# A change to a kernel

A Trainium2 kernel in raw Bass. Each change is traced through the code before it is run; then its result is given, and at the end why.

## The inputs

From the reference program:

~~~python
kernel_name = 'mk_xattn_ffn_d2_seqx_r8_ca89b7'
~~~

The reference program's inputs, by name, type and shape:

~~~text
x: float32 [64, 128, 128]
fside_BxSxS_0: float32 [64, 128, 128]
ctx_1024: float32 [64, 120, 128]
L0_xattn_Wq: float32 [128, 128]
L0_xattn_bq: float32 [128]
L0_xattn_Wk: float32 [128, 128]
L0_xattn_bk: float32 [128]
L0_xattn_Wv: float32 [128, 128]
L0_xattn_bv: float32 [128]
L0_xattn_Wp: float32 [128, 128]
L0_xattn_bp: float32 [128]
L0_ffn_wqkv: float32 [24, 128]
L0_ffn_w1: float32 [8, 704, 128]
L0_ffn_w2: float32 [8, 128, 352]
L1_xattn_W_q: float32 [128, 128]
L1_xattn_b_q: float32 [128]
L1_xattn_W_k: float32 [128, 128]
L1_xattn_b_k: float32 [128]
L1_xattn_W_v: float32 [128, 128]
L1_xattn_b_v: float32 [128]
L1_xattn_W_o: float32 [128, 128]
L1_xattn_b_o: float32 [128]
L1_ffn_Wg: float32 [8, 128]
L1_ffn_bg: float32 [8]
L1_ffn_W1: float32 [8, 64, 128]
L1_ffn_W2: float32 [8, 128, 64]
~~~

## The kernel

This version passes the check below. Parts that the changes do not touch are left out, as marked.

~~~python
import concourse.bass as bass
from concourse import mybir
from contextlib import ExitStack, contextmanager
import numpy as np
F32 = mybir.dt.float32
BF16 = mybir.dt.bfloat16
I32 = mybir.dt.int32
ACT = mybir.ActivationFunctionType
ALU = mybir.AluOpType
AX = mybir.AxisListType
B, S, D = 64, 128, 128
H, DH = 16, 8
SC = 120
E = 8
GB = 4
NG = B // GB
EPS = 1e-5
FIRST_STEP = -4
LOOP0 = 4
ONE_ONE = 0x3F803F80
NPART = 3
ROW_STEP = 5
# ... lines 23 to 28 stand in the diff
STACK_ROWS = SHIFT_ROW + 2
HALF = H // 2
PAIRS = H // 2
V_PAIR = 3 * (DH + 1)
V_COLUMNS = PAIRS * V_PAIR + DH + 1
def value_columns(v, quarter):
    at = (quarter + 1) * (DH + 1)
    return v[:, :, 0:PAIRS * V_PAIR].rearrange("s b (i c) -> s b i c", c=V_PAIR)[:, :, :, at:at + DH]
def pairs_of(t):
# ... lines 38 to 41 left out
    def sem(name):
        held.append(nc.alloc_semaphore(tag + name))
        return held[-1]
# ... lines 45 to 71 left out
def attention_layer(nc, x_in, x_out, side_t_in, ctx_in, ctx_t_in, layer, consts, route, stacks, second, expert_w=None,
                    head=None):
    first = layer == 0
# ... lines 75 to 77 left out
    NK = sum(KEYS)
    HPB = 2 if first else 4
    MT_PER_B = H // HPB
    MT_PER_U = MT_PER_B // 2
# ... lines 82 to 84 left out
    q_scr = nc.dram_tensor(tag + "q_rows", (2, 2, NPART, NPART, DH, H, 2, S), BF16, kind="Internal").ap()
    k_scr = nc.dram_tensor(tag + "k_rows", (2, 2, NPART, DH, H, 2, NK), BF16, kind="Internal").ap()
# ... lines 87 to 139 left out
        if not first and job[2] in ("KP", "VP") and 0 < (g + job_group(*job)).n + (job[2] == "VP") <= STORED - (job[2] == "KP"):
# ... lines 141 to 157 left out
    with ExitStack() as c:
        sb = lambda name, shape, dt=F32: c.enter_context(nc.sbuf_tensor(tag + name, shape, dt))
        pb = lambda name, shape, dt=F32: c.enter_context(nc.psum_tensor(tag + name, shape, dt))
        sem = c.enter_context(phase_semaphores(nc, tag))
# ... lines 162 to 175 left out
        q_parts = sb("q_parts_sb", [D, NPART, GB, S], BF16)
        k_parts = sb("k_parts_sb", [D, NPART, GB, NK], BF16)
        q_st, k_st = two(lambda p: stacks.of_queries(p)), two(lambda p: stacks.of_keys(p, NK))
        v_t = [two(lambda p: sb(f"v{t}_{p}", [KEYS[t], GB, V_COLUMNS])) for t in range(NT)]
        p_t = [two(lambda p: sb(f"p{t}_{p}", [KEYS[t], HALF * S])) for t in range(NT)]
# ... lines 181 to 183 left out
        neg_max = sb("neg_max", [S, GB, H])
        m_parts = two(lambda p: sb(f"m_parts{p}", [S, 2, H, 2], BF16))
        mT = two(lambda p: sb(f"mT{p}", [4 * H, S], BF16))
        o_sb = sb("o_sb", [D, 4 * S])
        rden = sb("rden", [S, 2, 4, 4])
        att = sb("att", [S, GB, H, DH])
        attT = sb("attT", [D, GB * S])
        out_t = two(lambda p: sb(f"out{p}", [S, GB, D]))
        NSC, NMX = 3, 2
        ps_sc = [pb(f"ps_sc{i}", [S, 4 * S]) for i in range(NSC)]
        ps_mx = [pb(f"ps_mx{i}", [S, 512]) for i in range(NMX)]
        ps_o = pb("ps_o", [D, 512])
        misc_banks = two(lambda p: pb(f"misc{p}", [D, 512]))
        x_loaded = two(lambda p: sem(f"x_loaded{p}"))
        src_loaded = [sem(f"src_loaded{i}") for i in range(NS)]
        if first:
# ... lines 200 to 205 stand in the diff
        q_written = [sem(f"q_written{pr}") for pr in range(2)]
        st_loaded = [[sem(f"st_loaded{p}{pr}") for pr in range(2)] for p in range(2)]
        shift_loaded = [[sem(f"shift_loaded{p}{k}") for k in range(2)] for p in range(2)]
        aggregated, rstd_ready, normed = sem("aggregated"), sem("rstd_ready"), sem("normed")
        stats_ready, eps_added = sem("stats_ready"), sem("eps_added")
        misc_filled, misc_emptied = sem("misc_filled"), two(lambda p: sem(f"misc_emptied{p}"))
        q_split, k_split, v_ctx_ready = sem("q_split"), sem("k_split"), sem("v_ctx_ready")
        if not first:
            k_cast, v_formed = sem("k_cast"), sem("v_formed")
        res_ready, split_step = sem("res_ready"), sem("split_step")
        q_cleared, first_split, steps = sem("q_cleared"), sem("first_split"), [0]
        passed = sem("passed")
        stack_filled = two(lambda p: sem(f"stack_filled{p}"))
# ... lines 219 to 226 left out
        mx_no = lambda g, b, k: (g.n * GB + b) * MT_PER_B + k
# ... lines 228 to 246 left out
        def _(sp):
# ... lines 248 to 260 left out
            def load_src(gl):
                q = gl.n % NS
                old = gl + -NS
                if stored_values(old):
                    wait(sp, misc_filled, job_done(old, "SV", old.n))
                else:
                    wait(sp, misc_filled, job_done(old, "VP"))
                sp.dma_start(srcT[q][:], (side_t_in if first else ctx_t_in)[gl.n]).then_inc(src_loaded[q], 16)
            def load_expert_weights():
                sp.wait_ge(max_filled, NG * GB * MT_PER_B)
# ... lines 271 to 273 left out
            def zero_spare_rows():
                for k in range(E):
                    sp.dma_start(route.xs[SPARE + k * S:SPARE + (k + 1) * S], route.zeros[:, k]).then_inc(route.zeroed, 16)
            def zero_second(gz):
                sp.dma_start(second[gz.n], route.zeros[:, 0:GB, 0:D]).then_inc(route.zeroed, 16)
            def zero_end_rows():
                sp.wait_ge(route.ends_ready, 1)
                for e in range(E):
                    row = sp.value_load(route.end_row[0:1, e:e + 1], min_val=e * REGION, max_val=e * REGION + TOKENS)
                    sp.dma_start(route.xs[bass.ds(row, S)], route.zeros[:, e]).then_inc(route.zeroed, 16)
            def step(g):
                p, g1, g2, g3, g4, gm = g.par, g + 1, g + 2, g + 3, g + 4, g + -1
                if first and g.n == 1:
                    zero_spare_rows()
                if first and g.n == NG:
                    load_expert_weights()
                if not first and g.n == NG - 2:
                    head.load(sp, stored)
                if not first and g.n == NG:
                    for k in range(HEAD_GROUPS):
# ... lines 294 to 299 stand in the diff
                    zero_second(g)
                def free(pr):
                    if g.exists:
# ... lines 303 to 308 stand in the diff
                    for pr in range(2):
                        scratch_free(gw + -2, pr)
                        sp.dma_start(k_scr[gw.par, pr].rearrange("c d h b s -> (d h) c (b s)"),
                                     k_parts[:, :, 2 * pr:2 * pr + 2].rearrange("r c b s -> r c (b s)")).then_inc(k_written, 16)
                def write_q(pr):
                    for k in range(NPART):
                        sp.dma_start(q_scr[p, pr, :, k].rearrange("a d h b s -> (d h) a (b s)"),
                                     q_parts[:, :, 2 * pr:2 * pr + 2].rearrange("r a b s -> r a (b s)")).then_inc(q_written[pr], 16)
                def load_k(pr):
                    for a in range(NPART):
                        sp.dma_start(k_st[p][a:TERM_TOP:ROW_STEP, pr].rearrange("r h b s -> r (h b s)"),
                                     k_scr[p, pr].rearrange("c d h b s -> (c d) (h b s)")).then_inc(st_loaded[p][pr], 16)
                def load_q(pr):
                    wait_apart(sp, q_written[pr], (g2.n + 1) * 16 * NPART, passed)
# ... lines 323 to 335 stand in the diff
                            store(gm)
                        wait_apart(sp, q_split, g2.n + 1, passed)
# ... lines 338 to 344 stand in the diff
                            load_k(0)
                            load_k(1)
                        wait(sp, q_split, g2.n + 1)
                        scratch_free(g, 0)
                        write_q(0)
                        if g.exists:
                            scratch_free(g, 1)
                            write_q(1)
                            free(0)
# ... lines 354 to 360 stand in the diff
                        load_q(1)
                if gm.exists and not (KP_FIRST and g2.exists):
                    store(gm)
                g_next = g4 if first else g + 5
                if g_next.exists:
                    if not first and g_next.n == 1:
# ... lines 367 to 373 stand in the diff
                        for k in range(NS):
                            load_src(g4 + k)
                    if g3.n == 0:
                        load_src(g3 + 4)
                        load_src(g3 + 5)
                    if g4.exists and g4.n >= STORED:
                        load_src(g4)
                    if g3.exists:
                        write_k(g3)
                    if g3.n == 0:
                        load_src(g3 + 6)
                        load_src(g3 + 7)
                if g2.exists:
                    free(1)
                    if first or g.exists:
                        load_k(1)
                        load_q(1)
# ... lines 391 to 396 left out
        def _(pool):
            def split(sources, parts, done, links):
                r, n0 = rem[:, :, 0:parts.shape[-1]], 0
                for src in sources:
                    n1 = n0 + src.shape[-1]
                    last = nc.gpsimd.tensor_tensor(r[:, :, n0:n1], src, parts[:, 0, :, n0:n1], ALU.subtract)
                    n0 = n1
                last.then_inc(split_step, 1)
                wait_apart(pool, split_step, links + 1, passed)
                nc.gpsimd.tensor_copy(parts[:, 1], r).then_inc(split_step, 1)
                wait_apart(pool, split_step, links + 2, passed)
                nc.gpsimd.tensor_tensor(parts[:, 2], r, parts[:, 1], ALU.subtract).then_inc(done, 1)
# ... lines 409 to 414 stand in the diff
                pool.wait_ge(x_loaded[g4.par], (g4.pair + 1) * 16)
                pool.dma_start(x_t[g4.n % NX][:], second[g4.n], accum_op=ALU.add).then_inc(routed_added[g4.par], 16)
            def step(g):
                g1, g2, g3 = g + 1, g + 2, g + 3
                later = g2.exists and g2.n > 0
                if first:
                    if later:
                        wait_apart(pool, q_split, g2.n, passed)
                        emptied(pool, g2, "KP")
                        pool.wait_ge(ctx_cast, g2.n + 1)
                        split([kf[:], ctx_T[g2.par][:]], k_parts, k_split, (g2.n - 1) * 4)
                    if g3.exists:
                        wait_apart(pool, aggregated, g3.n + 1, passed)
# ... lines 428 to 433 stand in the diff
                        for quarter in range(2):
                            last = nc.gpsimd.tensor_copy(value_columns(v_t[1][g1.par], quarter),
                                                         pairs_of(ctx_t[g1.par][:])[:, :, quarter])
                        last.then_inc(v_ctx_ready, 1)
                    if later:
                        emptied(pool, g2, "QP")
                        wait_apart(pool, k_split, g2.n + (1 if KP_FIRST else 0), passed)
                        split([qf[:]], q_parts, q_split, (g2.n - 1) * 4 + (2 if KP_FIRST else 0))
                    if g.exists:
                        pool.wait_ge(normed, g.n + 1)
# ... lines 444 to 448 left out
                    if (g + -1).exists and g.n < NG:
                        rt.normalise(pool, nc.gpsimd, g + -1)
                        rt.copy_rows(pool, nc.gpsimd, g + -1)
                    if g3.exists:
                        pool.wait_ge(rstd_ready, g3.n + 1)
                        wait(pool, misc_filled, job_done(g2, "XT"))
                    if g3.exists and g3.n > 0:
                        for b in range(GB):
# ... lines 457 to 462 stand in the diff
                else:
                    def deviation():
                        wait(pool, aggregated, g3.n + 1)
                        nc.gpsimd.tensor_scalar(rstd[:], mv[:, :, 1], EPS, None, ALU.add).then_inc(eps_added, 1)
                        wait(pool, eps_added, g3.n + 1)
                        nc.gpsimd.tensor_tensor(rstd[:], rstd[:], half_neg[:], ALU.pow).then_inc(rstd_ready, 1)
                    if g3.n == 0:
                        deviation()
                    if later:
                        emptied(pool, g2, "QP")
                        wait(pool, k_split, g2.n + 1)
                        split([qf[:]], q_parts, q_split, (g2.n - 1) * 4 + 2)
                    add_second(g + 4)
                    if g.n == -4:
                        fill_rest(1)
# ... lines 478 to 483 left out
                        split([kf_store[g3.n - 1] if stored_keys(g3) else kf[:]], k_parts, k_split, (g3.n - 1) * 4)
                    if g3.exists and g3.n > 0:
                        deviation()
                    if g.exists:
                        pool.wait_ge(normed, g.n + 1)
                        r = x_t[g.n % NX]
                        nc.gpsimd.tensor_tensor(r[:], r[:], bo_bc[:].unsqueeze(1).to_broadcast([S, GB, D]),
                                                ALU.add).then_inc(res_ready, 1)
# ... lines 492 to 498 stand in the diff
                rt.scattering_done(pool)
            else:
                head.deviation(pool, 0)
                head.deviation(pool, 1)
                head.form_gates(pool, 0)
                head.deviation(pool, 2)
                head.form_gates(pool, 1)
        @block.scalar
        def _(act):
            def evac(g, k, job):
# ... lines 509 to 514 left out
                if name == "QP":
                    wait(act, q_split, gj.n)
                    for pr in range(2):
                        wait(act, q_written[pr], gj.n * 16 * NPART)
                    for dst in (qf[:], q_parts[:, 0]):
                        ins = nc.scalar.activation(dst, by_batch(S), ACT.Identity, bias=bq, scale=float(DH) ** -0.5)
                elif name == "KP":
# ... lines 522 to 525 left out
                elif name == "SK":
                    ins = nc.scalar.activation(kf_store[b - 1], by_batch(n0), ACT.Identity, bias=bk, scale=1.0)
                elif name == "SV":
                    ins = nc.scalar.copy(v_store[b][0:n0], misc[0:n0, :].rearrange("s (b c) -> s b c", b=GB))
                elif name == "MT":
                    pr = b // 2
                    if (gj + -1).exists:
                        act.wait_ge(shift_loaded[(gj + -1).par][pr], ((gj + -1).pair + 1) * 32)
                    ins = nc.scalar.copy(mT[pr][:], misc[0:4 * H, 0:S // 2].bitcast(BF16))
                elif name == "XT":
                    ins = nc.scalar.copy(xnT[:], misc[:])
                elif name == "AT":
                    ins = nc.scalar.copy(attT[:], misc[:])
                elif name in ("RX", "RQ", "RC"):
                    ins = rt.take(act, gj, name, misc)
                elif name == "FX":
                    ins = nc.scalar.copy(head.xnT[b][:], by_batch(S))
                elif name == "FG":
                    ins = nc.scalar.copy(head.gateT[b][:], misc[0:E * GB, 0:S])
                ins.then_inc(bank_emptied, 1)
            def send_shifts(gj, pr):
                emptied(act, gj, "MT", 2 * pr)
                for r in range(2):
                    act.dma_start(q_st[gj.par][SHIFT_ROW + r:SHIFT_ROW + r + 1, pr],
                                  mT[pr][r * 2 * H:(r + 1) * 2 * H, :]).then_inc(shift_loaded[gj.par][pr], 16)
            def cast_stored_keys(g3):
                emptied(act, g3, "SK", g3.n)
                wait(act, k_split, g3.n)
                wait(act, k_written, g3.n * 32)
                nc.scalar.copy(k_parts[:, 0], kf_store[g3.n - 1]).then_inc(k_cast, 1)
            def cast_context(g2):
                act.wait_ge(ctx_T_loaded[g2.par], (g2.pair + 1) * 16)
# ... lines 558 to 563 stand in the diff
                act.wait_ge(sc_filled, n + 1)
                if i == 0:
                    wait(act, pv_done, g.n * UPS + u - 1)
                nc.scalar.activation(p_t[t][u % 2][:, quarter * 4 * S:(quarter + 1) * 4 * S], ps_sc[n % NSC][0:KEYS[t], :],
                                     ACT.Exp).then_inc(sc_read, 1)
            def step(g):
                for u in range(UPS):
                    for what, place in UNIT:
                        if what == "scores" and g.exists:
# ... lines 573 to 582 left out
                            rt.exponents(act, g + -2)
                        if first and (u, place) == (4, 0) and (g + -2).exists:
                            rt.gap_exponent(act, g + -2)
                        if (u, place) == ((1, 2) if first else (2, 0)) and g.exists:
                            send_shifts(g, 1)
                        if (u, place) == (5, 1) and (g + 1).exists:
                            send_shifts(g + 1, 0)
                    gp, up = prev_unit(g, u)
                    if u % 4 == 0 and gp.exists:
# ... lines 592 to 597 stand in the diff
            for p in range(2):
                for t in range(NT):
                    columns = v_t[t][p][:, :, 0:PAIRS * V_PAIR].rearrange("s b (i a d) -> s b i a d", a=3, d=DH + 1)
                    nc.vector.memset(columns[:, :, :, 0], 0.0)
                    nc.vector.memset(v_t[t][p][:, :, PAIRS * V_PAIR:], 0.0)
                    for a in range(1, 3):
                        nc.vector.memset(columns[:, :, :, a, DH], 1.0)
            nc.vector.memset(ps_o[:], 0.0).then_inc(o_read, 1)
            def clear_rest(p):
                nc.vector.memset(q_st[p][:].rearrange("r t h b s -> r (t h b s)").bitcast(I32), 0).then_inc(q_cleared, 1)
# ... lines 608 to 614 stand in the diff
            def evac(g, k, job):
                _, _, name, b = job
                gj = g + job_group(*job)
                dve.wait_ge(misc_filled, job_no(g, k) + 1)
                misc, bank_emptied = misc_banks[job_no(g, k) % 2], misc_emptied[job_no(g, k) % 2]
                if name == "XT":
                    nc.vector.tensor_copy(xnT[:], misc[:]).then_inc(bank_emptied, 1)
                elif name == "VP":
# ... lines 623 to 631 left out
                elif name == "OB":
# ... lines 633 to 645 left out
                elif name == "AT":
                    nc.vector.tensor_copy(attT[:], misc[:]).then_inc(bank_emptied, 1)
                elif name == "FL":
# ... lines 649 to 651 left out
                elif name == "OP":
# ... lines 653 to 665 left out
            def statistics(g3, part):
# ... lines 667 to 675 left out
                else:
                    wait_apart(dve, stats_ready, (g3.n + 1) * GB, passed)
                    if first:
                        wait(dve, normed, g3.n)
# ... lines 680 to 682 left out
            def normalise(g3, part):
# ... lines 684 to 689 left out
                if part == 1:
                    last.then_inc(normed, 1)
# ... lines 692 to 702 left out
            def shift_parts(g1, pr):
                dve.wait_ge(max_read, mx_no(g1, 2 * pr + 1, MT_PER_B - 1) + 1)
                wait(dve, misc_filled, job_done(g1 + -1, "MT", 2 * pr))
                mp, m = m_parts[pr], neg_max[:, 2 * pr:2 * pr + 2].rearrange("q i h -> q h i")
                nc.vector.tensor_copy(mp[:, 0], m).then_inc(m_first, 1)
                dve.wait_ge(m_first, g1.n * 2 + pr + 1)
                nc.vector.tensor_tensor(mp[:, 1], m, mp[:, 0], ALU.subtract).then_inc(m_ready, 1)
            def split_first(sources, parts, done):
                r, n0 = rem[:, :, 0:parts.shape[-1]], 0
                for src in sources:
                    n1 = n0 + src.shape[-1]
# ... lines 714 to 732 left out
                split_first([kf[:]], k_parts, k_split)
            def between(g, u, k):
                if (u, k) in INPUT_STAGES and (g + 3).exists:
                    stage, part = INPUT_STAGES[u, k]
                    stage(g + 3, part)
                if first and (u, k) in ROUTE_STAGES:
                    behind, stage, part = ROUTE_STAGES[u, k]
                    if (g + -behind).exists:
# ... lines 741 to 749 stand in the diff
                    for what, i in UNIT:
                        if what == "job":
                            if (u, i) == (0, 0) and stored_values(g):
                                form_values(g)
                            for k, j in jobs_at(g, u, i, ON_DVE):
                                evac(g, k, j)
                            if first and (g.n, u, i) == (-3, 2, 0):
                                normalise(g + 3, 0)
                                normalise(g + 3, 1)
                        elif what == "max":
# ... lines 760 to 790 left out
        def _(pe):
            mm = nc.tensor.matmul
            def fill(g, k, job):
# ... lines 794 to 801 left out
                if name == "XT":
                    pe.wait_ge(normed, gj.n + 1)
                    for j in range(GB):
                        last = nc.tensor.transpose(misc[:, j * S:(j + 1) * S], xn[:, j], ident[:])
                elif name == "QP":
                    emptied(pe, gj, "XT")
                    last = mm(misc[:], wq[:], xnT[:], start=True, stop=True)
                elif name in ("KP", "SK"):
# ... lines 810 to 812 left out
                elif name in ("VP", "SV"):
# ... lines 814 to 818 left out
                elif name == "MT":
                    pe.wait_ge(m_ready, gj.n * 2 + b // 2 + 1)
                    last = nc.tensor.transpose(misc[0:4 * H, 0:S // 2].bitcast(BF16), m_parts[b // 2][:].rearrange("q r h i -> q (r h i)"), ident_bf[:])
                elif name == "OB":
# ... lines 823 to 825 left out
                elif name == "AT":
# ... lines 827 to 829 left out
                elif name == "OP":
# ... lines 831 to 833 left out
                elif name == "FX":
                    pe.wait_ge(head.normed, b + 1)
                    for j in range(GB):
                        last = nc.tensor.transpose(misc[:, j * S:(j + 1) * S], head.xn[:, j], ident[:])
                elif name == "FL":
                    pe.wait_ge(head.loaded, 16 * 4)
# ... lines 840 to 842 left out
                elif name == "FG":
# ... lines 844 to 846 left out
            def scores(g, u, i):
# ... lines 848 to 851 left out
                    pe.wait_ge(shift_loaded[p][b // 2], (g.pair + 1) * 32)
                wait(pe, sc_read, n - NSC + 1)
                k0 = sum(KEYS[:t])
                for j in range(4):
                    h = hf * HALF + quarter * 4 + j
                    last = mm(ps_sc[n % NSC][0:KEYS[t], j * S:(j + 1) * S], k_st[p][:, b // 2, h, b % 2, k0:k0 + KEYS[t]],
                              q_st[p][:, b // 2, h, b % 2], start=True, stop=True)
                last.then_inc(sc_filled, 1)
# ... lines 860 to 866 stand in the diff
                    h = k * HPB + j
                    last = mm(ps_mx[i % NMX][:, j * NK:(j + 1) * NK], q_st[p][0:TERM_TOP, b // 2, h, b % 2],
                              k_st[p][0:TERM_TOP, b // 2, h, b % 2], start=True, stop=True)
                last.then_inc(max_filled, 1)
            def weighted_values(g, u, quarter):
                b, hf, p = u // 2, u % 2, g.par
                if u == 0 and quarter == 0:
                    if stored_values(g):
# ... lines 875 to 892 left out
            def step(g):
                g1 = g + 1
                for u in range(UPS):
                    gp, up = prev_unit(g, u)
                    for what, i in UNIT:
# ... lines 898 to 900 left out
                        elif what == "scores" and g.exists:
                            scores(g, u, i)
                        elif what == "max" and g1.exists:
                            max_tile(g1, u // 2, (u % 2) * MT_PER_U + i)
                        elif what == "values" and gp.exists:
# ... lines 906 to 909 left out
def diagonal(nc, pool, t, cleared, done):
    nc.gpsimd.memset(t[:], 0.0).then_inc(cleared, 1)
    pool.wait_ge(cleared, 1)
    nc.gpsimd.affine_select(out=t[:], in_=t[:], compare_op=ALU.not_equal, fill=1.0, base=0,
                            pattern=[[-1, t.shape[-1]]], channel_multiplier=1).then_inc(done, 1)
def constants(nc, c, w_attn, b_attn, b_rows, wqkv_t, route):
    sb = lambda name, shape, dt=F32: c.enter_context(nc.sbuf_tensor("C_" + name, shape, dt))
    ident, ident_bf, half_neg = sb("ident", [128, 128]), sb("ident_bf", [128, 128], BF16), sb("half_neg", [S, GB])
    w, bias, bias_bc = sb("w", [D, 8, D]), sb("bias", [D, 4]), sb("bias_bc", [S, 4, D])
    route.ident, route.half_neg = ident, half_neg
    route.before, route.ones, route.wT = sb("before", [128, 128], BF16), sb("ones", [128, 128], BF16), sb("wT", [D, 3 * E])
    with ExitStack() as p:
        sem = p.enter_context(phase_semaphores(nc, "C_"))
# ... lines 923 to 931 left out
        def _(pool):
# ... lines 933 to 951 left out
            done(nc.gpsimd.memset(route.zeros[:], 0.0))
            done(nc.gpsimd.iota(route.zeros[:, :, D + 1].bitcast(I32), pattern=[[S, E]], base=TOKENS * TOP,
# ... lines 954 to 963 left out
TOKENS = B * S
F = 352
TOP = 2
REGION = TOKENS + S
# ... lines 968 to 975 left out
class Router:
    def __init__(self, nc, c, route, sem, out_t, passed, emptied):
        self.nc, self.route = nc, route
        self.out_t, self.passed, self.emptied = out_t, passed, emptied
        sb = lambda name, shape, dt=F32: c.enter_context(nc.sbuf_tensor("R_" + name, shape, dt))
# ... lines 981 to 995 left out
        (self.stats_ready, self.aggregated, self.eps_added, self.rstd_ready, self.normed, self.shifted, self.exp_ready,
         self.gap_ready, self.e2_ready, self.hits_ready, self.slot_ready, self.order, self.copied) = (sem("R_" + n) for n in (
             "stats_ready", "aggregated", "eps_added", "rstd_ready", "normed", "shifted", "exp_ready", "gap_ready",
# ... lines 999 to 1006 left out
    def statistics(self, dve, g, part):
# ... lines 1008 to 1013 left out
        else:
            wait_apart(dve, self.stats_ready, (g.n + 1) * GB, self.passed)
            wait(dve, self.normed, g.n)
# ... lines 1017 to 1019 left out
    def normalise(self, eng, vec, g):
# ... lines 1021 to 1026 left out
        last.then_inc(self.normed, 1)
    def copy_rows(self, eng, vec, g):
        rows = self.xn[g.n % XN_RING]
        eng.wait_ge(self.normed, g.n + 1)
        wait(eng, self.scattered[g.n % XN_RING][1], g.n // XN_RING * GB * 16)
        vec.tensor_copy(rows[:, 1, :, 0:D], rows[:, 0, :, 0:D]).then_inc(self.copied, 1)
    def form_products(self, dve, g, part):
# ... lines 1034 to 1039 left out
        elif part == 1:
# ... lines 1041 to 1053 left out
    def form_logits(self, dve, g, part):
# ... lines 1055 to 1059 left out
        elif part == 1:
# ... lines 1061 to 1067 left out
    def pick(self, dve, g, part):
# ... lines 1069 to 1075 left out
        elif part == 1:
# ... lines 1077 to 1084 left out
    def form_slots(self, dve, g, part):
# ... lines 1086 to 1092 left out
        elif part == 1:
# ... lines 1094 to 1097 left out
        elif part == 2:
            self.after(dve, g, "picked_pos")
            self.made(v.tensor_reduce(self.slot_f[:], self.picked_pos[:], AX.X, ALU.add))
        else:
# ... lines 1102 to 1105 left out
            v.tensor_scalar(self.xn[g.n % XN_RING][:, :, :, D + 1].bitcast(I32), self.route.row_i[:], float(g.n * TOP * GB * S),
# ... lines 1107 to 1133 left out
    def take(self, act, g, name, misc):
        if name == "RX":
            return self.nc.scalar.copy(self.xnT[:], misc[:])
        if name == "RQ":
            return self.nc.scalar.copy(self.qkv[:].rearrange("s b e -> s (b e)"), misc[:, 0:GB * 3 * E])
        return self.nc.scalar.copy(self.ranks[:].rearrange("s b e -> s (b e)"), misc[:, 0:(GB + 1) * E])
# ... lines 1140 to 1145 left out
    def fill(self, pe, g, name, misc):
        mm = self.nc.tensor.matmul
        if name == "RX":
            pe.wait_ge(self.normed, g.n + 1)
            for b in range(GB):
                last = self.nc.tensor.transpose(misc[:, b * S:(b + 1) * S], self.xn[g.n % XN_RING][:, 0, b, 0:D], self.route.ident[:])
        elif name == "RQ":
# ... lines 1153 to 1167 left out
    def deviation(self, pool, g):
        wait(pool, self.normed, g.n)
# ... lines 1170 to 1192 left out
class Stacks:
    def __init__(self, nc, c):
        two = lambda name, columns: [c.enter_context(nc.sbuf_tensor(f"{name}{p}", [128, columns], BF16)) for p in range(2)]
        self.q, self.k = two("stack_q", 4 * H * S), two("stack_k", 4 * H * (S + SC))
    def of_queries(self, p):
        return self.q[p][0:STACK_ROWS].rearrange("r (t h b s) -> r t h b s", t=2, h=H, b=2)
    def of_keys(self, p, n):
        return self.k[p][0:STACK_ROWS, 0:4 * H * n].rearrange("r (t h b s) -> r t h b s", t=2, h=H, b=2)
    def spare(self, p, i, n):
        return self.k[p][:, 4 * H * SC:].bitcast(F32)[:, i * n:(i + 1) * n]
# ... lines 1203 to 1206 left out
class Route:
    def __init__(self, nc, c, xs):
        sb = lambda name, shape, dt=F32: c.enter_context(nc.sbuf_tensor("route_" + name, shape, dt))
        sem = c.enter_context(phase_semaphores(nc, "route_"))
# ... lines 1211 to 1214 left out
        self.iota_e, self.iota_ei = sb("iota_e", [S, E]), sb("iota_ei", [S, E], I32)
        self.euler, self.neg_one = sb("euler", [S, GB]), sb("neg_one", [S, GB])
        self.row_i = sb("row_i", [S, TOP, GB], I32)
        self.tile_row, self.tile_expert = sb("tile_row", [S, TILE_COLUMNS], I32), sb("tile_expert", [S, TILE_COLUMNS], I32)
        self.end_row, self.zeros = sb("end_row", [1, E], I32), sb("zeros", [S, E, ROW])
        self.iota_t, self.iota_ti = sb("iota_t", [S, TILE_COLUMNS]), sb("iota_ti", [S, TILE_COLUMNS], I32)
        self.nf, self.ni, self.nt_i, self.ntf, self.te, self.delta = (sb(n, [S, E], dt) for n, dt in
            (("nf", F32), ("ni", I32), ("nt_i", I32), ("ntf", F32), ("te", F32), ("delta", F32)))
        self.tmask, self.tm2 = sb("tmask", [S, TILE_COLUMNS, E]), sb("tm2", [S, TILE_COLUMNS, E])
        self.tef, self.trf = sb("tef", [S, TILE_COLUMNS]), sb("trf", [S, TILE_COLUMNS])
def expert_tiles(nc, ys, route, stacks):
    xs, tile_row, tile_expert = route.xs, route.tile_row, route.tile_expert
    with ExitStack() as c:
        sb = lambda name, shape, dt=F32: c.enter_context(nc.sbuf_tensor("M_" + name, shape, dt))
        pb = lambda name, shape, dt=F32: c.enter_context(nc.psum_tensor("M_" + name, shape, dt))
        sem = c.enter_context(phase_semaphores(nc, "M_"))
# ... lines 1231 to 1249 left out
        def has(t):
            return 0 <= t < TILES
# ... lines 1252 to 1259 left out
        def _(sp):
            sp.wait_ge(route.zeroed, (2 * E + NG) * 16)
            def step(t):
                tl = t + 6
                if has(tl):
                    if has(tl - NX):
# ... lines 1266 to 1270 left out
        def _(pool):
            def step(t):
                ts = t - 1
                if has(ts):
# ... lines 1275 to 1283 left out
        def _(pe):
            def step(t):
                tx, th, ty = t + 2, t + 1, t
                if has(tx):
# ... lines 1288 to 1291 left out
                if has(th):
# ... lines 1293 to 1301 left out
                if has(ty):
# ... lines 1303 to 1312 left out
        def _(act):
            act.wait_ge(route.w1_loaded, 16)
            def step(t):
                tw, th = t + 3, t + 1
                if has(tw):
                    e_w = expert_of(act, tw)
                    wait(act, g_done, tw - NW + 1)
                    nc.scalar.copy(w1[tw % NW][:], w1_all[:, bass.ds(e_w * W1, W1)]).then_inc(w1_ready, 1)
                if has(th):
# ... lines 1322 to 1327 left out
        def _(dve):
            v = nc.vector
            def prepare_stacks(k):
                for rows, value in ((stacks.of_queries(0), 0), (stacks.of_keys(0, SC), ONE_ONE)):
                    row = rows.rearrange("r t h b s -> r (t h b s)").bitcast(I32)
                    n = row.shape[-1] // PIECES
                    v.memset(row[:, k * n:(k + 1) * n], value)
            dve.wait_ge(route.w2_loaded, 16)
            def step(t):
                tx, th, ty = t + 2, t + 1, t
                if has(tx):
# ... lines 1339 to 1341 left out
                if has(tx):
# ... lines 1343 to 1346 left out
                if has(th):
# ... lines 1348 to 1354 left out
                if has(ty):
# ... lines 1356 to 1365 left out
class AdapterHead:
    def __init__(self, nc, c, route, x_v, wg_t, bg, W1_t, W2_t):
        sb = lambda name, shape, dt=F32: c.enter_context(nc.sbuf_tensor("F_" + name, shape, dt))
        sem = c.enter_context(phase_semaphores(nc, "F0_"))
        two = lambda f: [f(0), f(1)]
        self.nc, self.route, self.x_v = nc, route, x_v
# ... lines 1372 to 1386 left out
        self.loaded, self.x_loaded = sem("loaded"), [sem(f"x_loaded{i}") for i in range(X_RING)]
        self.stats_ready, self.aggregated, self.eps_added, self.rstd_ready, self.normed = (sem(n) for n in (
            "stats_ready", "aggregated", "eps_added", "rstd_ready", "normed"))
# ... lines 1390 to 1393 left out
    def load(self, sp, stored):
# ... lines 1395 to 1398 left out
        sp.dma_start(self.wgT[:], wg_t).then_inc(self.loaded, 16)
        sp.dma_start(self.bg_bc[:], bg.unsqueeze(0).to_broadcast([S, E])).then_inc(self.loaded, 16)
        sp.dma_start(self.w1T[:], W1_t).then_inc(self.loaded, 16)
        sp.dma_start(self.w2T[:], W2_t).then_inc(self.loaded, 16)
# ... lines 1403 to 1410 left out
    def deviation(self, pool, g):
        pool.wait_ge(self.aggregated, g + 1)
        wait(pool, self.normed, g)
# ... lines 1414 to 1416 left out
    def normalise(self, dve, g):
# ... lines 1418 to 1421 left out
        last.then_inc(self.normed, 1)
# ... lines 1423 to 1466 left out
def adapter_layer(nc, x_v, o_v, head):
    CH = ER // 128
    NXT, NH, NGB, NX = 4, 3, 3, 8
    with ExitStack() as c:
        sb = lambda name, shape, dt=F32: c.enter_context(nc.sbuf_tensor("F_" + name, shape, dt))
        pb = lambda name, shape, dt=F32: c.enter_context(nc.psum_tensor("F_" + name, shape, dt))
        sem = c.enter_context(phase_semaphores(nc, "F_"))
# ... lines 1474 to 1489 left out
        aggregated, rstd_ready, normed = head.aggregated, head.rstd_ready, head.normed
# ... lines 1491 to 1497 left out
        def has(g):
            return 0 <= g < NG
# ... lines 1500 to 1507 left out
        def _(sp):
# ... lines 1509 to 1515 left out
            def step(g):
# ... lines 1517 to 1521 left out
                if has(g + 6):
                    load_x(g + 6)
                if has(gm):
# ... lines 1525 to 1534 left out
        def _(pool):
            def deviation(g):
                pool.wait_ge(aggregated, g + 1)
                pool.wait_ge(normed, g)
# ... lines 1539 to 1545 left out
            def step(g):
# ... lines 1547 to 1549 left out
                if has(g + 4):
                    deviation(g + 4)
                if has(g + 3):
# ... lines 1553 to 1555 left out
        def _(pe):
            def turn_x(g):
                pe.wait_ge(normed, g + 1)
# ... lines 1559 to 1568 left out
            def turn_gates(g):
                pe.wait_ge(gates_ready, g + 1)
                wait(pe, gateT_ready, past(g))
                nc.tensor.transpose(ps_g[:, 0:S], gate_e[g % 2][:].rearrange("s e b -> s (e b)"), ident[:]).then_inc(gate_turned, 1)
            def hide(g, j):
                n = g * CH + j
                if j == 0:
                    wait(pe, xT_ready, past(g) + 1)
                wait(pe, gelu_ready, n - NH + 1)
                nc.tensor.matmul(ps_h[n % NH][:], w1T[:, j * 128:(j + 1) * 128], xnT[g % NXT][:].rearrange("d b s -> d (b s)"),
                                 start=True, stop=True).then_inc(hidden, 1)
            def add_up(g, b):
                if b == 0:
                    pe.wait_ge(gated, (g + 1) * CH)
                    wait(pe, summed, g - 1)
                for j in range(CH):
                    last = nc.tensor.matmul(ps_y[g % 2][:, b * D:(b + 1) * D], hg[g % 2][:, j, b * S:(b + 1) * S], w2T[:, j],
                                            start=(j == 0), stop=(j == CH - 1))
# ... lines 1587 to 1595 stand in the diff
                    logits(2)
                    hide(0, 3)
                if has(g + 3):
                    turn_x(g + 3)
                if has(g - 1):
                    add_up(g - 1, 0)
                if has(g) and g > 0:
# ... lines 1603 to 1616 stand in the diff
            run(step)
        @block.scalar
        def _(act):
            def gelu(g, j):
                n = g * CH + j
                act.wait_ge(hidden, n + 1)
                wait(act, gated, n - NH + 1)
                nc.scalar.activation(h_t[n % NH][:], ps_h[n % NH][:], ACT.Gelu).then_inc(gelu_ready, 1)
            def take_x(g):
                act.wait_ge(x_turned, past(g) + 1)
                wait(act, hidden, (g - NXT + 1) * CH)
                nc.scalar.copy(xnT[g % NXT][:], ps_x[:]).then_inc(xT_ready, 1)
            def normalise(g):
# ... lines 1630 to 1633 left out
                                                scale=rstd[:, j:j + 1])
                last.then_inc(normed, 1)
            def take_gates(g):
                act.wait_ge(gate_turned, past(g) + 1)
                act.wait_ge(gate_written[g % 2], g // 2 * 16)
                if has(g - 2):
                    act.wait_ge(spread_loaded[(g - 2) % NGB], ((g - 2) // NGB + 1) * 32)
                nc.scalar.copy(gateT[g % 2][:], ps_g[:, 0:S]).then_inc(gateT_ready, 1)
# ... lines 1642 to 1650 stand in the diff
                    gelu(0, 2)
                    gelu(0, 3)
                if has(g + 3):
                    take_x(g + 3)
                if has(g + 4):
# ... lines 1656 to 1667 stand in the diff
            v_ = nc.vector
            def gate(g, j):
                n = g * CH + j
                if j == 0:
                    dve.wait_ge(spread_loaded[g % NGB], (g // NGB + 1) * 32)
                    wait(dve, y_done, g - 1)
                dve.wait_ge(gelu_ready, n + 1)
                v_.tensor_tensor(hg[g % 2][:, j], h_t[n % NH][:], spread[g % NGB][:, j], ALU.mult).then_inc(gated, 1)
# ... lines 1676 to 1683 left out
            def step(g):
                if g == 0:
                    statistics(3)
                elif has(g + 4):
                    statistics(g + 4)
                for j in range(2):
                    if has(g):
# ... lines 1691 to 1696 left out
                if has(g + 3):
                    pick(g + 3)
                for j in range(2):
                    if has(g) and g > 0:
                        gate(g, 2 + j)
                gy = g - 1
                if has(gy):
# ... lines 1704 to 1714 left out
        route, stacks = Route(nc, c, xs), Stacks(nc, c)
# ... lines 1716 to 1722 left out
def laid_out(inputs):
    a = {name: np.asarray(array) for name, array in inputs.items()}
    groups = lambda t: t.reshape(NG, GB, t.shape[1], D)
    by_dim = lambda t: t.reshape(*t.shape[:-1], H, DH).swapaxes(-1, -2).reshape(t.shape)
    rows_by_dim = lambda t: by_dim(t.T).T
    by_pair = lambda t: t.reshape(*t.shape[:-1], 2, 2, 4, DH).swapaxes(-2, -3).reshape(t.shape)
# ... lines 1729 to 1748 left out
def kernel(**inputs):
# ... lines 1750 to 1753 left out
    for name, array in laid_out(inputs).items():
        array = np.ascontiguousarray(array)
        arrays["in_" + name] = array
        tensors[name] = nc.dram_tensor("in_" + name, array.shape, mybir.dt.from_np(array.dtype), kind="ExternalInput").ap()
# ... lines 1758 to 1761 left out
~~~

## The check

Each version is built for the chip and then run in the instruction-level simulator with its race detector on. The run must end, and the outputs must be finite and agree with the reference within bounds. A version can fail by a data race, a semaphore race, a deadlock, NaN or inf, wrong values, a read of memory that it has not written, or a refusal by the build. The simulator fills memory that was never written with NaN and refuses most reads of bytes that still belong to an earlier tile. The race detector takes semaphore waits and drains, with what follows from them, as order. Queue order serves between TensorE's matmuls and transposes, except in the row-tile case below; on another engine it does not order a compute instruction's write after an earlier compute instruction's read, whatever the distance. It also counts as data races, when nothing orders them, two engines on one PSUM bank and 32-partition quadrant, reads included; two matmuls from different row tiles of one tiling mode into one bank and quadrant; and two Pool instructions in which different Q7 cores both read or both write the same 16 partitions, the cores being counted from each operand's start partition. A wait on an engine's compute instruction covers its earlier compute instructions. Most reads of SBUF or PSUM bytes last written under another tensor's name are refused, padding included.

## Change 1, to the kernel above

~~~diff
--- before.py
+++ after.py
@@ -23,6 +23,7 @@
 BLOCK_ROWS = NPART * DH
 TERM_TOP = ROW_STEP * (BLOCK_ROWS - 1) + NPART
 SHIFT_ROW = 120
+CLEAR_PIECES = 4
 STORED = 8
 HEAD_GROUPS = 2
 HEAD_JOBS = ("FX", "FL", "FG")
@@ -200,6 +201,8 @@
             ctx_loaded, ctx_T_loaded = two(lambda p: sem(f"ctx_loaded{p}")), two(lambda p: sem(f"ctx_T_loaded{p}"))
             ctx_cast = sem("ctx_cast")
         stored = two(lambda p: sem(f"stored{p}"))
+        if first:
+            first_half_loaded = sem("first_half_loaded")
         if not first:
             routed_added = two(lambda p: sem(f"routed_added{p}"))
         k_written = sem("k_written")
@@ -294,6 +297,8 @@
                         emptied(sp, gm, "FG", k)
                         head.write_gates(sp, k)
                     head.spread_first(sp)
+                if first and g3.n == 0:
+                    load_src(g3)
                 if first and g3.exists:
                     load_ctx(g3)
                 if first and g.exists:
@@ -303,6 +308,8 @@
                         wait_apart(sp, sc_filled, sc_no(g, 4 * pr + 4, 0), passed)
                 def scratch_free(gs, pr):
                     if gs.exists:
+                        if first and gs.n == 0 and pr == 0:
+                            sp.wait_ge(first_half_loaded, 16 * 2 * NPART)
                         wait(sp, st_loaded[gs.par][pr], (gs.pair + 1) * 16 * 2 * NPART)
                 def write_k(gw):
                     wait(sp, k_split, gw.n + 1)
@@ -323,13 +330,27 @@
                     for a in range(NPART):
                         sp.dma_start(q_st[p][a:TERM_TOP:ROW_STEP, pr].rearrange("r h b s -> r (h b s)"),
                                      q_scr[p, pr, a].rearrange("c d h b s -> (c d) (h b s)")).then_inc(st_loaded[p][pr], 16)
+                def load_heads(h0, h1, loaded):
+                    for a in range(NPART):
+                        sp.dma_start(k_st[0][a:TERM_TOP:ROW_STEP, 0, h0:h1].rearrange("r h b s -> r (h b s)"),
+                                     k_scr[0, 0, :, :, h0:h1].rearrange("c d h b s -> (c d) (h b s)")).then_inc(loaded, 16)
+                    sp.wait_ge(q_cleared, CLEAR_PIECES)
+                    sp.wait_ge(q_written[0], 16 * NPART)
+                    for a in range(NPART):
+                        sp.dma_start(q_st[0][a:TERM_TOP:ROW_STEP, 0, h0:h1].rearrange("r h b s -> r (h b s)"),
+                                     q_scr[0, 0, a, :, :, h0:h1].rearrange("c d h b s -> (c d) (h b s)")).then_inc(loaded, 16)
+                def load_first_half():
+                    load_heads(0, HALF, first_half_loaded)
+                def load_second_half():
+                    load_heads(HALF, H, st_loaded[0][0])
                 def store(gs):
                     emptied(sp, gs, "OP")
                     sp.dma_start(x_out[gs.n], out_t[gs.par][:]).then_inc(stored[gs.par], 16)
                 if g2.exists:
                     if g.n == -1 or (g.n == -2 and first):
-                        sp.wait_ge(stack_filled[p], 1)
-                        sp.wait_ge(q_cleared, p + 1 if first else 1)
+                        if not first:
+                            sp.wait_ge(stack_filled[p], 1)
+                            sp.wait_ge(q_cleared, 1)
                     if KP_FIRST:
                         write_k(g2)
                         if gm.exists:
@@ -338,7 +359,12 @@
                         write_q(0)
                         wait(sp, k_written, (g2.n + 1) * 32)
                         free(0)
-                        load_k(0)
+                        if g.n < 0:
+                            sp.wait_ge(stack_filled[p], 1 if p else 2)
+                        if g2.n == 0:
+                            load_first_half()
+                        else:
+                            load_k(0)
                     else:
                         wait(sp, k_written, (g2.n + 1) * 32)
                         if not g.exists:
@@ -354,7 +380,12 @@
                             load_k(0)
                     if not first and not g.exists:
                         write_q(1)
-                    load_q(0)
+                    if first and g2.n == 0:
+                        load_second_half()
+                    else:
+                        if first and g.n < 0:
+                            sp.wait_ge(q_cleared, (p + 1) * CLEAR_PIECES)
+                        load_q(0)
                     if first:
                         write_q(1)
                     elif not g.exists:
@@ -367,7 +398,7 @@
                         load_x(g4)
                     load_x(g_next)
                 if first:
-                    if g3.exists:
+                    if g3.exists and g3.n > 0:
                         load_src(g3)
                 else:
                     if g4.n == 0:
@@ -409,6 +440,9 @@
             def fill_rest(p):
                 nc.gpsimd.memset(k_st[p][:].rearrange("r t h b s -> r (t h b s)").bitcast(I32), ONE_ONE).then_inc(stack_filled[p], 1)
                 pool.wait_ge(stack_filled[p], 1)
+            def fill_pair(pr):
+                nc.gpsimd.memset(k_st[0][:, pr].rearrange("r h b s -> r (h b s)").bitcast(I32), ONE_ONE).then_inc(stack_filled[0], 1)
+                pool.wait_ge(stack_filled[0], pr + 1)
             def add_second(g4):
                 if not g4.exists:
                     return
@@ -428,6 +462,9 @@
                         nc.gpsimd.tensor_scalar(rstd[:], mv[:, :, 1], EPS, None, ALU.add).then_inc(eps_added, 1)
                         wait_apart(pool, eps_added, g3.n + 1, passed)
                         nc.gpsimd.tensor_tensor(rstd[:], rstd[:], half_neg[:], ALU.pow).then_inc(rstd_ready, 1)
+                    if g3.n == 0:
+                        pool.wait_ge(normed, 1)
+                        fill_pair(1)
                     if g1.exists:
                         wait_apart(pool, pv_done, (g1.n - 1) * UPS, passed)
                         wait_apart(pool, ctx_loaded[g1.par], (g1.pair + 1) * 16, passed)
@@ -457,6 +494,8 @@
                             last = nc.gpsimd.tensor_scalar(xn[:, b], x_t[g3.n % NX][:, b], mv[:, b, 0:1], rstd[:, b:b + 1],
                                                            ALU.subtract, ALU.mult)
                         last.then_inc(normed, 1)
+                    if g.n == -2:
+                        fill_rest(1)
                     if (g + -2).exists:
                         for k in range(TOP):
                             rt.scatter(pool, g + -2, k)
@@ -492,7 +531,7 @@
             if first:
                 for rows in rt.xn:
                     nc.gpsimd.memset(rows[:, :, :, D:ROW], 0.0)
-                fill_rest(0)
+                fill_pair(0)
                 pool.wait_ge(route.consts_loaded, 48)
             run_steps(pool, step, LAST_STEP)
             if first:
@@ -558,6 +597,12 @@
                 wait(act, k_split, g2.n)
                 wait(act, k_written, g2.n * 32)
                 nc.scalar.copy(k_parts[:, 0, :, S:], ctx_T[g2.par][:]).then_inc(ctx_cast, 1)
+            def clear_queries(p):
+                row = q_st[p][:].rearrange("r t h b s -> r (t h b s)").bitcast(F32)
+                n = row.shape[-1] // CLEAR_PIECES
+                zeros = route.zeros[0:STACK_ROWS].rearrange("s e c -> s (e c)")[:, 0:n]
+                for k in range(CLEAR_PIECES):
+                    nc.scalar.copy(row[:, k * n:(k + 1) * n], zeros).then_inc(q_cleared, 1)
             def exponent(g, u, i):
                 t, quarter = CHUNKS[i]
                 n = sc_no(g, u, i)
@@ -592,6 +637,10 @@
                         act.wait_ge(pv_done, gp.n * UPS + up + 1)
                         wait(act, recip_ready, gp.n * 2 + up // 4)
                         nc.scalar.copy(o_sb[:], ps_o[:]).then_inc(o_read, 1)
+                if first and g.n == -2:
+                    clear_queries(1)
+            if first:
+                clear_queries(0)
             run_steps(act, step, LAST_STEP)
         @block.vector
         def _(dve):
@@ -608,7 +657,6 @@
             def set_ones(p):
                 nc.vector.memset(k_st[p][:].rearrange("r t h b s -> r (t h b s)").bitcast(I32), ONE_ONE).then_inc(stack_filled[p], 1)
             if first:
-                clear_rest(0)
                 dve.wait_ge(route.consts_loaded, 48)
             else:
                 clear_rest(1)
@@ -741,9 +789,6 @@
                         stage(rt, dve, g + -behind, part)
             def step(g):
                 g1 = g + 1
-                if first and g.n == -1:
-                    clear_rest(1)
-                    set_ones(1)
                 if not first and g.n == -2:
                     split_first_group(g + 2)
                 for u in range(UPS):
@@ -860,7 +905,12 @@
             def max_tile(g, b, k):
                 p = g.par
                 i = mx_no(g, b, k)
-                if k == 0 and b % 2 == 0:
+                if first and g.n == 0 and b == 0:
+                    if k == 0:
+                        pe.wait_ge(first_half_loaded, 16 * 2 * NPART)
+                    elif k == MT_PER_B // 2:
+                        pe.wait_ge(st_loaded[0][0], 16 * 2 * NPART)
+                elif k == 0 and b % 2 == 0:
                     pe.wait_ge(st_loaded[p][b // 2], (g.pair + 1) * 16 * 2 * NPART)
                 wait(pe, max_read, i - NMX + 1)
                 for j in range(HPB):
@@ -1587,9 +1637,14 @@
                 if b == GB - 1:
                     last.then_inc(y_done, 1)
             def step(g):
-                for j in range(2):
-                    if has(g):
-                        hide(g, j)
+                if has(g):
+                    hide(g, 0)
+                if g == 1:
+                    turn_gates(2)
+                if g > 0 and has(g + 2):
+                    turn_gates(g + 2)
+                if has(g):
+                    hide(g, 1)
                 if g == 0:
                     turn_x(2)
                     hide(0, 2)
@@ -1603,14 +1658,10 @@
                     hide(g, 2)
                 if has(g + 3):
                     logits(g + 3)
-                if g == 1:
-                    turn_gates(2)
                 if has(g - 1):
                     add_up(g - 1, 1)
                 if has(g) and g > 0:
                     hide(g, 3)
-                if g > 0 and has(g + 2):
-                    turn_gates(g + 2)
                 for j in range(2):
                     if has(g - 1):
                         add_up(g - 1, 2 + j)
@@ -1642,9 +1693,14 @@
                 act.wait_ge(gateT_ready, past(g) + 1)
                 head.write_gates(act, g)
             def step(g):
-                for j in range(2):
-                    if has(g):
-                        gelu(g, j)
+                if has(g):
+                    gelu(g, 0)
+                if g == 1:
+                    take_gates(2)
+                if g > 0 and has(g + 2):
+                    take_gates(g + 2)
+                if has(g):
+                    gelu(g, 1)
                 if g == 0:
                     take_x(2)
                     normalise(3)
@@ -1656,12 +1712,8 @@
                     normalise(g + 4)
                 if has(g) and g > 0:
                     gelu(g, 2)
-                if g == 1:
-                    take_gates(2)
                 if has(g) and g > 0:
                     gelu(g, 3)
-                if g > 0 and has(g + 2):
-                    take_gates(g + 2)
             run(step)
         @block.vector
         def _(dve):
~~~

### Trace

1. Inventory of the diff, in order.
- `CLEAR_PIECES = 4`; new semaphore `first_half_loaded` (layer 0).
- SP: `load_src(g3)` moves earlier for group 0; `scratch_free` gains a wait; `load_heads` loads heads 0:8 and 8:16 of `k_st[0]`/`q_st[0]` pair 0; the waits on `stack_filled` and `q_cleared` move.
- Pool: `fill_pair(0)` before the steps, `fill_pair(1)` at g=-3, `fill_rest(1)` at g=-2.
- ACT: `clear_queries(0)` before the steps and `clear_queries(1)` after step -2, source `route.zeros`.
- DVE: the layer 0 `clear_rest` and `set_ones` calls go.
- PE: `max_tile` waits split for group 0, b=0.
- Adapter: `turn_gates` and `take_gates` move after the first `hide`/`gelu`.

2. `load_src(g3)` at g=-3 covers group 0. The later call is guarded by `g3.n > 0`, so it is issued once. Its slot has no older group to await. Closed.

3. Does the split load count right? `load_heads` issues 3 key and 3 query DMAs, so 96. `first_half_loaded` is awaited at `16 * 2 * NPART` = 96, and the second half gives `st_loaded[0][0]` 96, the old value for group 0. Group 2 then reaches 192 as before. `max_tile` with HPB=2 has MT_PER_B=8; k=0..3 use heads 0..7, k=4..7 heads 8..15, and k==4 waits for the second half. Scores follow a shift that needs all maxima of the pair. Closed.

4. Scratch reads: `q_written[0]` is awaited at 48 after `write_q(0)`, and `k_written` is awaited before the loads. Reuse of the scratch by group 2 waits both semaphores through `scratch_free(g, 0)` at `gs.n == 0`. Closed.

5. Key fill: `stack_filled[0]` reaches 1 from `fill_pair(0)` and 2 from `fill_pair(1)`; SP at g=-2 waits 2. `fill_rest(1)` gives `stack_filled[1]` 1, awaited at g=-1. `fill_pair(1)` waits `normed` 1, raised by DVE `normalise(g + 3, 1)` at g=-3. Pool raises `rstd_ready` before that wait, so no cycle shows. Layer 1 keeps its waits for p=1 under `if not first`. Whether `KP_FIRST` equals `first` is not printed, but `write_k(g3)` in the other branch makes both at once implausible.

6. Query clear order: ACT raises `q_cleared` 4 times per stack. SP waits 4 inside `load_heads` for stack 0 and `(1 + 1) * CLEAR_PIECES` = 8 at g=-1. All increments are from one in-order engine. The shift rows 120 and 121 are written after MT, which follows maxima and loads, hence after the clear. Order closes.

7. Is the operand in range? `q_st` holds 4·16·128 = 8192 bf16 per row, 4096 as F32, so n = 1024. `zeros` is `[S, E, ROW]`, with ROW at least D+2 = 130 because column D+1 is indexed; 8·130 = 1040, so the slice fits.

8. Is that source all zero? The constants code runs `memset(route.zeros[:], 0.0)` and then `iota(route.zeros[:, :, D + 1].bitcast(I32), pattern=[[S, E]], base=TOKENS * TOP,`. So column D+1 = 129 of each e holds the integer 16384 + 128e plus a possible partition term (line left out). `zero_second` takes only `0:D` and avoids it. `clear_queries` flattens `(e c)` and takes 0:1024, which does not avoid it. With ROW=130 the columns are 129, 259, ..., 909 for e=0..6. The true ROW is not printed.

9. What does the query stack hold then? The copy is F32 to F32 on ACT. 16384 = 0x00004000 is an fp32 subnormal. The Trainium skill's page on ScalarE activation tables reports results matching its evaluation steps on subnormals for the tested functions; it does not say that Copy flushes them. If kept, the low bf16 half is 0x4000 = 2.0 for e=0, 0x4080 = 4.0 for e=1, and 0x4300 = 128.0 for e=6, the high half being 0. Each piece k repeats this at bf16 offset 2048k + 1818 for e=6, a real query column.

10. Are those bytes overwritten? Loads write rows `a:TERM_TOP:ROW_STEP`, a=0..2, with TERM_TOP = 5·23+3 = 118. Rows 5i+3, 5i+4 below 118 and rows 118, 119 are never loaded; shifts write 120 and 121. Keys hold `ONE_ONE` in those rows. So each such query column gains a constant over all keys.

11. Does softmax cancel it? Rows below 118 enter the maximum too (`q_st[p][0:TERM_TOP...]`) and are subtracted through the shift. Rows 118 and 119 are outside the maximum but inside `scores`, which multiplies all 122 rows (`k_st[p][:, ...]`). The exponent argument is therefore raised by at least 128 + 128 = 256 at e=6. With a partition multiplier of 1, row 118 holds 0x4376 = 246 and row 119 holds 247, a rise of 493. fp32 exp overflows near 88, so the key with the maximum gives inf in `p_t`. The weighted values and their sum become inf or NaN (inf·0 against the zero columns of `v_t`). The previous clear, an I32 memset of 0, had no such residue.

12. Adapter: at g=1 PE runs `hide(1,0)`, `turn_gates(2)`, `turn_gates(3)`; ACT runs `gelu(1,0)`, `take_gates(2)`, `take_gates(3)`. `turn_gates(3)` waits for `take_gates(2)`, which needs only `gelu(1,0)` and hence `hide(1,0)`. Gates of group 3 come from `pick(3)` in DVE step 0. `take_gates(g + 2)` waits for the spread of g, which `gate(g, 0)` needs as well. No cycle appears in the printed lines; the SP and Pool lines are left out.

13. Weighing: the waits and counts close. The certain content fault is `route.zeros` with its iota column used as a zero source. It stays hidden only if the ACT copy flushes subnormals, or if ROW is so wide that only small e fall in the slice. The forecast is that exp overflows in layer 0 for the affected query columns and inf or NaN appears on the way.

Verdict before the run: it produces NaN or inf (chance of passing: 24 in 100).

### Result

The version produced NaN or inf.

~~~text
NonfiniteError: dt.float32@L0_ps_sc2_set:[[512, 128], [1, 512]]_acted has 384 nonfinite elements, 0.5859375%
~~~

## Trying a fix

Steps 8 to 11 found this. In `L0_ps_sc2`, 384 of 128·512 elements are three query columns over 128 partitions: with partition multiplier 1, e=4, 5 and 6 exceed exp's range; e=3 adds about 62. The repair must supply only zeros; columns `0:D` give 8·128 = n exactly.

~~~diff
--- before.py
+++ after.py
@@ -601,7 +601,7 @@
                 row = q_st[p][:].rearrange("r t h b s -> r (t h b s)").bitcast(F32)
                 n = row.shape[-1] // CLEAR_PIECES
-                zeros = route.zeros[0:STACK_ROWS].rearrange("s e c -> s (e c)")[:, 0:n]
+                zeros = route.zeros[0:STACK_ROWS, :, 0:D]
                 for k in range(CLEAR_PIECES):
-                    nc.scalar.copy(row[:, k * n:(k + 1) * n], zeros).then_inc(q_cleared, 1)
+                    nc.scalar.copy(row[:, k * n:(k + 1) * n].rearrange("r (e c) -> r e c", c=D), zeros).then_inc(q_cleared, 1)
             def exponent(g, u, i):
                 t, quarter = CHUNKS[i]
~~~

Each piece has 1024 F32 elements and the source now has 8 blocks of 128 zeros, so the whole query stack is cleared and neither spare row adds to a score. The `q_cleared` counts stay 4 and 8. The strided source shape should be accepted. What remains is a race in the moved fills or a cycle in the moved adapter calls, which this early stop could have hidden. Chance of passing: 85 in 100.

The patched version passed the check.

The run confirms that zeros from columns `0:D` are enough; the patched version was not run on a chip. The patch cures the fault: the ACT clear, its four pieces and its counts stay, and it adds no wait and gives up nothing. The partition multiplier of 1 rests on a left-out line, and so does the ROW = 130 behind the try's sums; a pass does not prove either. The printed lines show no second place to mend.

## Why change 1 failed

The rule is arithmetic on bit patterns: a small integer, harmless as an fp32 subnormal, can leave a large bf16 value in its low half when the bytes are read as bf16. It comes from the `iota` line, the F32 view in `clear_queries` and the BF16 stacks. Before the change, an I32 memset of 0 cleared the stack.

On a chip (not run), harm is likely but not settled. The Trainium skill's activation-table page reports bitwise agreement on subnormals for the functions tested.

The trace in hindsight. Step 8 decided it by finding the `iota` column inside the flattened slice; steps 9 and 10 carried it into query columns, in rows that no load overwrites, and step 11 to the overflow.

The failing run settles two doubts of step 13: the simulator kept the subnormals, and the slice reached large e. The count of 384 also fits ROW = 130 and the partition step of one, guesses in steps 7 to 11; with no partition step e=4 would add only 64, leaving two overflowing columns, 256 elements. Step 11 follows only the maximum key, while the count fits all 128 keys of three columns. That run stopped before its weighted values.

Step 5 guessed at `KP_FIRST`, and step 12 rested partly on left-out SP and Pool lines. Its words that `take_gates(2)` "needs only `gelu(1,0)`" are too narrow: the printed code also has it wait for `gate_turned`, for `gate_written[0]` at 16 and for the spread of group 0. The patched version keeps both pieces of code unchanged and passes.

To carry over. When a clear is changed from a memset to a copy from a shared "zeros" tensor, find every later writer of that tensor and check that the slice, flattened views included, avoids those columns; integer bits there are small as fp32 but can be large values once read as bf16.
